# A change to a kernel

A Trainium2 kernel in raw Bass. Each change is traced through the code before it is run; then its result is given, and at the end why.

## The inputs

From the reference program:

~~~python
kernel_name = 'mk_xattn_ffn_d2_seqx_r8_496b78'
~~~

The reference program's inputs, by name, type and shape:

~~~text
x: float32 [64, 64, 256]
ctx_2048: float32 [64, 64, 256]
mask_BxS2_ik0: int32 [64, 64]
L0_xattn_W_q: float32 [64, 512]
L0_xattn_W_kv: float32 [64, 1024]
L0_xattn_W_out: float32 [512, 64]
L0_xattn_b_out: float32 [64]
L0_ffn_gate_w: float32 [16, 256]
L0_ffn_w1: float32 [16, 64, 256]
L0_ffn_w2: float32 [16, 256, 64]
L0_ffn_w3: float32 [16, 64, 256]
L0_ffn_ws_gate: float32 [256, 256]
L0_ffn_ws_up: float32 [256, 256]
L0_ffn_ws_down: float32 [256, 256]
L0_ffn_shared_gate_w: float32 [1, 256]
L1_xattn_Wq: float32 [256, 256]
L1_xattn_bq: float32 [256]
L1_xattn_Wk: float32 [256, 256]
L1_xattn_bk: float32 [256]
L1_xattn_Wv: float32 [256, 256]
L1_xattn_bv: float32 [256]
L1_xattn_Wo: float32 [256, 256]
L1_xattn_bo: float32 [256]
L1_xattn_ln_gamma: float32 [256]
L1_xattn_ln_beta: float32 [256]
L1_xattn_residual_scale: float32 []
L1_ffn_gate_w: float32 [32, 256]
L1_ffn_gate_b: float32 [32]
L1_ffn_w_gate: float32 [32, 256, 128]
L1_ffn_b_gate: float32 [32, 128]
L1_ffn_w_up: float32 [32, 256, 128]
L1_ffn_b_up: float32 [32, 128]
L1_ffn_w_down: float32 [32, 128, 256]
L1_ffn_b_down: float32 [32, 256]
~~~

## The kernel

This version passes the check below. Parts that the changes do not touch are left out, as marked.

~~~python
import concourse.bass as bass
from concourse import mybir
from contextlib import ExitStack
F32 = mybir.dt.float32
BF16 = mybir.dt.bfloat16
I32 = mybir.dt.int32
ALU = mybir.AluOpType
ACT = mybir.ActivationFunctionType
AX = mybir.AxisListType
P = 128
B, S, H = 64, 64, 256
T = B * S
NT = T // P
KT = H // P
EPS = 1e-5
A_HEADS = 8
# ... lines 17 to 38 stand in the diff
    def __call__(self, name, shape, dt=F32):
        words = 1
        for n in shape[1:]:
            words *= n
        first = self.used
        self.used += words
        view = self.whole[0:shape[0], first:first + words]
        if dt != F32:
            view = view.bitcast(dt)
        if len(shape) == 2:
            return view
        dims = dict(zip("abcdef", shape[1:]))
        return view.rearrange(f"p ({' '.join(dims)}) -> p {' '.join(dims)}", **dims)
class Stages:
    def __init__(self, ctx, nc, name, words):
        self.ctx, self.nc = ctx, nc
        self.semaphores = []
        ctx.callback(self.clear)
        self.arena = ctx.enter_context(nc.sbuf_tensor(f"{name}_arena", [P, words], F32))
        self.banks = ctx.enter_context(nc.psum_tensor(f"{name}_banks", [P, 8, 512], F32))
    def clear(self):
        self.nc.clear_and_free_semaphores(self.semaphores)
        self.nc.all_engine_barrier()
    def retire(self, count):
        self.nc.clear_and_free_semaphores(self.semaphores[:count])
        del self.semaphores[:count]
class Stage:
    def __init__(self, stages, name, arena=None):
        self.stages, self.nc, self.name = stages, stages.nc, name
        self.arena = stages.arena if arena is None else arena
        self.used = [0]
    def part(self, name):
        part = Stage(self.stages, name, self.arena)
        part.used = self.used
        return part
    def sbuf(self, name, shape, dt=F32):
        if dt != F32:
            return self.stages.ctx.enter_context(self.nc.sbuf_tensor(f"{self.name}_{name}", shape, dt))
        words = 1
        for n in shape[1:]:
            words *= n
        first = self.used[0]
        self.used[0] += words
        view = self.arena[0:shape[0], first:first + words]
        if len(shape) == 2:
            return view
        dims = dict(zip("abcdef", shape[1:]))
        return view.rearrange(f"p ({' '.join(dims)}) -> p {' '.join(dims)}", **dims)
    def bank(self, first, count=1):
        return self.stages.banks[:, first, :] if count == 1 else self.stages.banks[:, first:first + count, :]
    def sem(self, name):
# ... lines 90 to 139 stand in the diff
    ph = Stage(stages, "attn0")
    ph.used[0] = first
    x_sb, a_dup, b_dup, ctx_d, ident = sb["x"], sb["a_dup"], sb["b_dup"], sb["ctx_d"], sb["ident"]
    xn = ph.sbuf("xn", [P, 2, A_N])
    total = ph.sbuf("row_sum", [P, 1])
# ... lines 145 to 160 left out
    loaded = [ph.sem("tile_loaded0"), ph.sem("tile_loaded1")]
# ... lines 162 to 172 left out
    def done(eng, s, it, per, index):
        if isinstance(it, int):
            if it * per + index >= 0:
                eng.wait_ge(s, it * per + index + 1)
        else:
            eng.wait_ge(s, it * per + (index + 1))
# ... lines 179 to 184 left out
    def tile_loaded(eng, it, t):
        eng.wait_ge(loaded[t % 2], 32 * (t // 2 + 1))
    def rows_loaded(eng, t):
        eng.wait_ge(x_loaded[t % 3], 16 * (t // 3 + 1))
# ... lines 189 to 194 left out
    def _(sp):
        def load(it, t):
            tile = it * 2 + t
            for c in range(2):
                sp.dma_start(ctx_d[c * S:(c + 1) * S, t % 2, :, :],
                             ins["ctx"][bass.ds(tile * 2, 2), :, :].rearrange("b s n -> s b n"))\
                  .then_inc(loaded[t % 2], 16)
        def load_rows(t):
            sp.dma_start(x_sb[:, bass.ds(t, 1), :].rearrange("p a n -> p (a n)"),
# ... lines 204 to 212 stand in the diff
            step_done(sp, s_made, 0, 2 * TILE * t + 2 * TILE - 1)
            load(0, t + 2)
            if t + 3 < NT:
                load_rows(t + 3)
    @block.tensor
    def _(pe):
        def queries_values(it, p):
            t, c = p // TILE, p % TILE
            kt, part = c % KT, c // KT
# ... lines 222 to 233 stand in the diff
                                        b_dup[half, part * A_N:(part + 1) * A_N], start=True, stop=True)
            last.then_inc(qv_made, 1)
        def scores(it, n):
            p, b = n // 2, n % 2
            pair_done(pe, q_ready, it, p)
            step_done(pe, exp_ready, it, n - 2)
            for qt in range(2):
                for h in range(2):
                    half = slice(h * S, (h + 1) * S)
                    last = nc.tensor.matmul(ps_s[:, b, 2 * h + qt, :], q_sb[half, p % 2, b, qt * P:(qt + 1) * P],
                                            ctx_d[half, p // TILE % 2, b, :], start=True, stop=True)
            last.then_inc(s_made, 1)
        def transposes(it, n):
# ... lines 247 to 252 stand in the diff
                        half = slice(d * S, (d + 1) * S)
                        last = nc.tensor.transpose(ps_t[:, d, kt, c * S:(c + 1) * S],
                                                   prob[half, n % 4, c, kt * P:(kt + 1) * P], ident[half, half])
            last.then_inc(t_made, 1)
        def outputs(it, p):
# ... lines 258 to 262 left out
            for h in range(2):
                head = p % TILE * 2 + h
                for kt in range(KT):
                    for b in range(2):
                        last = nc.tensor.matmul(ps_qo[b * S:(b + 1) * S, 0, 0:A_N],
                                                vb[:, p // TILE % 2, kt, b, head * S:(head + 1) * S],
                                                prob_t[:, p % 2, b, kt, 2 * h:2 * h + 2, :],
                                                start=(h == 0 and kt == 0), stop=(h == 1 and kt == KT - 1))
            last.then_inc(o_made, 1)
        def period(it, r):
            if exists(it, r + 1):
# ... lines 274 to 279 stand in the diff
                transposes(it, 2 * r)
            if exists(it, r - 1):
                outputs(it, r - 1)
            if exists(it, r):
# ... lines 284 to 286 left out
    def _(act):
# ... lines 288 to 291 left out
        def copy_values(it, v):
            t, c = v // TILE, v % TILE
            kt, part = c % KT, c // KT
# ... lines 295 to 310 left out
        def norm_apply(it, t):
# ... lines 312 to 314 left out
            nc.scalar.activation(xn[:, t % 2, :], tile, ACT.Identity, bias=shift[:, 0:1], scale=rstd[:, 0:1])\
                .then_inc(xn_ready, 1)
        def exps(it, n):
            step_done(act, max_ready, it, n)
            step_done(act, t_made, it, n - 4)
            step_done(act, rsum_ready, it, n - 2)
            for c in range(4):
# ... lines 322 to 327 stand in the diff
                copy_values(it, r + 2)
            if r % TILE == 1 and exists(it, r + TILE - 1):
                norm_apply(it, r // TILE + 1)
            for b in range(2):
# ... lines 332 to 340 left out
    def _(dve):
# ... lines 342 to 349 left out
        def copy_transposed(it, n):
            step_done(dve, t_made, it, n)
            pair_done(dve, o_made, it, n // 2 - 2)
            nc.vector.tensor_copy(prob_t[:, n // 2 % 2, n % 2, :, :, :].rearrange("p k c (d s) -> p d (k c) s", d=2),
                                  ps_t[:, :, :, :].rearrange("p d k (c s) -> p d (k c) s", s=S)).then_inc(t_ready, 1)
        def residual(it, p):
            tile = x_sb[:, bass.ds(it * 2 + p // TILE, 1), :].rearrange("p a n -> p (a n)")
# ... lines 357 to 362 stand in the diff
                nc.vector.tensor_tensor(tile, ps_qo[:, 0, 0:A_N], tile, ALU.add).then_inc(x_ready, 1)
        def period(it, r):
            if exists(it, r + 1):
                maxima(it, 2 * r + 2)
# ... lines 367 to 370 left out
                reciprocals(it, 2 * r + 2)
            if exists(it, r - 1) and r < TOTAL:
                residual(it, r - 1)
            if exists(it, r):
# ... lines 375 to 380 stand in the diff
    def _(pool):
        def normalise(it, n):
            step_done(pool, rsum_ready, it, n)
            nc.gpsimd.tensor_tensor(prob[:, n % 4, :, :], prob[:, n % 4, :, :],
                                    rsum[:, n % 2, :].unsqueeze(2).to_broadcast([P, 4, A_N]),
                                    ALU.mult).then_inc(prob_ready, 1)
        def mean(it, t):
            tile_done(pool, total_ready, it, t)
            tile_done(pool, shift_ready, it, t - 1)
            nc.gpsimd.tensor_tensor(negmean[:, :], total[:, :], over_n[:, 0:1], ALU.mult).then_inc(mean_ready, 1)
        def inverse_deviation(it, t):
            tile_done(pool, squares_ready, it, t)
            tile_done(pool, rstd_ready, it, t - 1)
# ... lines 394 to 399 stand in the diff
            tile_done(pool, rstd_ready, it, t)
            nc.gpsimd.tensor_tensor(shift[:, :], negmean[:, :], rstd[:, :], ALU.mult).then_inc(shift_ready, 1)
# ... lines 402 to 407 stand in the diff
                mean(it, r // TILE + 2)
            if r % TILE == 0 and exists(it, r + TILE):
                inverse_deviation(it, r // TILE + 1)
                mean_shift(it, r // TILE + 1)
# ... lines 412 to 414 left out
    def finished(eng):
        pair_done(eng, x_ready, 0, TOTAL - 1)
    return ending[0], finished
# ... lines 418 to 423 left out
class Moe:
    def __init__(self, nc, name, experts, top, inner):
        self.name, self.E, self.K, self.I = name, experts, top, inner
        self.CAP = T + P
        self.NB = (T * top + experts * (P - 1)) // P + 1
        self.NB += -self.NB % 8
        self.spare = self.NB - T * top // P
        assert self.spare * P <= self.CAP
        rows = experts * self.CAP + self.spare * P
        self.rows_in = nc.dram_tensor(name + "_rows_in", (rows, RW), F32, kind="Internal").ap()
        self.by_token = nc.dram_tensor(name + "_by_token", (DUMP + P, H), F32, kind="Internal").ap()
    def tables(self, ctx, nc, views=None):
        def sbt(name, shape, dt):
            if views is not None and dt != BF16:
                return views(name, shape, dt)
            return ctx.enter_context(nc.sbuf_tensor(self.name + name, shape, dt))
        E, K = self.E, self.K
        self.place = sbt("_place", [P, NG, K, GT], I32)
        self.weight = sbt("_weight", [P, NG, K, GT], F32)
        self.chosen = sbt("_chosen", [P, NT, K], F32)
        self.iota = sbt("_iota", [P, GT * K, E], F32)
        self.region = sbt("_region", [P, GT, E], F32)
        self.total = sbt("_total", [P, E], BF16)
        self.block_expert = sbt("_block_expert", [1, self.NB], I32)
        self.block_row = sbt("_block_row", [1, self.NB], I32)
        self.pad_row = sbt("_pad_row", [1, E], I32)
def zero_operands(ph, block, nc, sb, w_down0, inner):
    zeroed = ph.sem("operands_zeroed")
    @block.vector
    def _(dve):
# ... lines 454 to 467 stand in the diff
        nc.gpsimd.memset(sb["zeros"][:, :], 0.0).then_inc(made, 1)
        nc.gpsimd.iota(sb["block_iota"][:, :], pattern=[[1, 256]], base=0, channel_multiplier=0,
                       allow_small_or_imprecise_dtypes=True).then_inc(made, 1)
        pool.wait_ge(made, 5)
        nc.gpsimd.affine_select(out=sb["before"][:, :], in_=sb["before"][:, :], compare_op=ALU.is_gt, fill=0.0,
                                base=0, pattern=[[1, P]], channel_multiplier=-1).then_inc(made, 1)
        nc.gpsimd.affine_select(out=sb["upto"][:, :], in_=sb["upto"][:, :], compare_op=ALU.is_ge, fill=0.0,
                                base=0, pattern=[[1, P]], channel_multiplier=-1).then_inc(made, 1)
        for m in moes:
            nc.gpsimd.iota(m.iota[:, :, :], pattern=[[0, GT * m.K], [1, m.E]], base=0, channel_multiplier=0,
                           allow_small_or_imprecise_dtypes=True).then_inc(made, 1)
            nc.gpsimd.iota(m.region[:, :, :], pattern=[[0, GT], [m.CAP, m.E]], base=0, channel_multiplier=0,
                           allow_small_or_imprecise_dtypes=True).then_inc(made, 1)
            nc.gpsimd.iota(m.place[:, :, :, :], pattern=[[GT * P * m.K, NG], [1, m.K], [P * m.K, GT]], base=0,
                           channel_multiplier=m.K).then_inc(made, 1)
            nc.gpsimd.memset(m.total[:, :], 0.0).then_inc(made, 1)
# ... lines 484 to 496 stand in the diff
class Tables:
    def __init__(self, ph, m, bias):
        E, NB = m.E, m.NB
        self.bias = bias
        self.first = ph.sbuf("first_blocks", [E, NB])
        self.of_block = ph.sbuf("expert_of_block", [E, NB])
        self.bias_made = ph.sem("block_bias_made")
        self.count = ph.sbuf("count", [E, 4])
        self.count_i = ph.sbuf("count_i", [E, 1], I32)
        self.blocks = ph.sbuf("blocks", [E, 1])
        self.below = ph.sbuf("below", [E, NB])
        self.row = ph.sbuf("row", [1, 3, NB])
        self.pe_done = ph.sem("tables_products")
        self.dve_done = ph.sem("tables_steps")
        self.tables_ready = ph.sem("tables_ready")
        self.padded = [ph.sem("padding_written0"), ph.sem("padding_written1")]
class Entered:
    def __init__(self, m, tb, later_written, later_count):
        self.m, self.tb, self.later_written, self.later_count = m, tb, later_written, later_count
    def tables(self, eng):
        eng.wait_ge(self.tb.dve_done, 9 if self.tb.bias is None else 12)
    def __call__(self, pool):
        self.tables(pool)
        if self.tb.bias is not None:
            pool.wait_ge(self.tb.bias_made, 2)
        for padding_written in self.tb.padded:
            pool.wait_ge(padding_written, 16 * (self.m.E // 2))
        pool.wait_ge(self.later_written, self.later_count)
def table_products(nc, sb, m, tb, ps):
    E, NB = m.E, m.NB
    def counts(pe):
        nc.tensor.matmul(ps[0][0:E, 0:1], m.total[:, :], sb["ones"][:, 0:1], start=True, stop=True)
        nc.tensor.matmul(ps[1][0:1, 0:E], sb["ones"][:, 0:1], m.total[:, :], start=True, stop=True).then_inc(tb.pe_done, 1)
    def ends(pe):
        pe.wait_ge(tb.dve_done, 4)
        nc.tensor.matmul(ps[2][0:E, 0:1], sb["upto"][0:E, 0:E], tb.blocks[:, :], start=True, stop=True).then_inc(tb.pe_done, 1)
    def blocks_below(pe):
        pe.wait_ge(tb.dve_done, 5)
        nc.tensor.matmul(ps[3][0:1, 0:NB], sb["onesf"][0:E, 0:1], tb.below[:, :], start=True, stop=True)
        nc.tensor.matmul(ps[3][0:1, 256:256 + NB], tb.blocks[:, :], tb.below[:, :], start=True, stop=True).then_inc(tb.pe_done, 1)
    return counts, ends, blocks_below
def table_steps(nc, sb, m, tb, ps):
    E, NB = m.E, m.NB
    count, count_i, blocks, below, row = tb.count, tb.count_i, tb.blocks, tb.below, tb.row
    pe_done, dve_done, tables_ready = tb.pe_done, tb.dve_done, tb.tables_ready
    def sizes(dve):
        dve.wait_ge(pe_done, 1)
        nc.vector.tensor_scalar(count[:, 0:1], ps[0][0:E, 0:1], float(P - 1), None, ALU.add).then_inc(dve_done, 1)
        nc.vector.tensor_tensor(m.pad_row[:, :], ps[1][0:1, 0:E], m.region[0:1, 0, :], ALU.add).then_inc(tables_ready, 1)
# ... lines 546 to 551 left out
    def blocks_before(dve):
        dve.wait_ge(pe_done, 2)
        nc.vector.tensor_copy(count[:, 1:2], ps[2][0:E, 0:1]).then_inc(tables_ready, 1)
        dve.wait_ge(tables_ready, 2)
        nc.vector.tensor_scalar(below[:, :], sb["block_iota"][0:E, 0:NB], count[:, 1:2], None, ALU.is_ge).then_inc(dve_done, 1)
    def rows(dve):
        dve.wait_ge(pe_done, 3)
        nc.vector.tensor_scalar(m.block_expert[:, :], ps[3][0:1, 0:NB], float(E - 1), None, ALU.min).then_inc(dve_done, 1)
        nc.vector.tensor_scalar(row[:, 0, :], ps[3][0:1, 0:NB], float(m.CAP), None, ALU.mult).then_inc(dve_done, 1)
        nc.vector.tensor_tensor(row[:, 1, :], sb["block_iota"][0:1, 0:NB], ps[3][0:1, 256:256 + NB], ALU.subtract).then_inc(dve_done, 1)
# ... lines 562 to 577 left out
    def _(act):
        pad(act, mybir.EngineType.Activation, 1)
    @block.sync
    def _(sp):
        pad(sp, mybir.EngineType.SP, 0)
        for s in tb.padded:
            sp.wait_ge(s, 16 * (E // 2))
def block_tables(block, nc, sb, m, tb, ps, counts_final):
    E, NB = m.E, m.NB
# ... lines 587 to 591 left out
    def _(pe):
        counts_final(pe)
        counts(pe)
        ends(pe)
        blocks_below(pe)
        if tb.bias is not None:
            pe.wait_ge(dve_done, 12)
            for u in range(2):
                last = nc.tensor.matmul(ps[0][0:m.I, u * 256:u * 256 + NB], tb.bias[:, u, :], tb.of_block[:, :], start=True, stop=True)
            last.then_inc(tb.bias_made, 1)
    @block.vector
    def _(dve):
        sizes(dve)
        blocks_before(dve)
        rows(dve)
        if tb.bias is not None:
            nc.vector.tensor_tensor(count[:, 2:3], count[:, 1:2], blocks[:, :], ALU.subtract).then_inc(dve_done, 1)
            dve.wait_ge(dve_done, 10)
            nc.vector.tensor_scalar(tb.first[:, :], sb["block_iota"][0:E, 0:NB], count[:, 2:3], None, ALU.is_ge).then_inc(dve_done, 1)
            dve.wait_ge(dve_done, 11)
            nc.vector.tensor_tensor(tb.of_block[:, :], tb.first[:, :], below[:, :], ALU.subtract).then_inc(dve_done, 1)
            dve.wait_ge(tb.bias_made, 1)
            nc.vector.tensor_copy(m.block_bias[:, :, :], ps[0][0:m.I, :].rearrange("p (u n) -> p u n", u=2)[:, :, 0:NB])\
                .then_inc(tb.bias_made, 1)
            dve.wait_ge(tb.bias_made, 2)
    table_pads(block, nc, sb, m, tb)
ALPHA, LIMIT = 1.702, 7.0
def experts(stages, block, nc, sb, m, w_gu, w_down, bias, entered):
    NB, I = m.NB, m.I
    HALVES = P // I
    BODY, RING, OUTS, TAILS = 6, 4, 8, 16
    ph = Stage(stages, f"{m.name}_experts")
# ... lines 624 to 626 left out
    gate = ph.sbuf("gate", [P, 2, 2 // HALVES, P])
# ... lines 628 to 655 left out
    def half(b):
# ... lines 657 to 659 left out
    def block_experts(engine_type):
        loaded = {}
        def of_pair(it, r):
            first = r // 2 * 2
# ... lines 664 to 670 left out
    def _(sp):
        top = m.E * m.CAP + (m.spare - 1) * P
        entered.tables(sp)
        def load(r):
            _, at = nc.values_load_multi_w_load_instructions(
                m.block_row[0:1, 2 * r:2 * r + 2], (mybir.EngineType.SP,), min_val=0,
                max_val=top, skip_runtime_bounds_check_because="block_tables makes rows of whole blocks")
            if r == 0:
                sp.wait_ge(opened, 1)
            if r >= BODY:
                sp.wait_ge(tails_kept, r - BODY + 1)
            for b in range(2):
                sp.dma_start(rows[:, r % BODY, b, :], m.rows_in[bass.ds(at[b], P), :]).then_inc(rows_loaded[r % BODY], 16)
        for r in range(NP):
            load(r)
# ... lines 686 to 804 left out
    def _(pool):
        for s in dict.fromkeys((x_made, x_ready, w_ready, gu_made, gate_ready, gu_used, function_ready, a_ready, y_made, y_ready)):
            pool.sem_inc(s, LD)
        entered(pool)
        pool.sem_inc(opened, 1)
        def store(it, r):
            done(pool, y_ready, it, r)
            pool.sem_inc(passed, 1)
            for b in range(2):
                place = dest[:, r % TAILS, b:b + 1].bitcast(I32)
                pool.indirect_dma_start(m.by_token, bass.IndirectOffsetOnAxis(ap=place, axis=0),
                                        outs[:, r % OUTS, b, :], None, bounds_check=T * m.K - 1, oob_is_err=False)\
                    .then_inc(rows_stored[r % OUTS], 16)
        for r in range(NP):
            store(0, r)
# ... lines 820 to 823 left out
class Routing:
    def __init__(self, ph, nc, sb, m, wg, bias):
        ph = ph.part(f"{m.name}_routing")
        E, K = m.E, m.K
        self.nc, self.sb, self.m, self.wg, self.bias = nc, sb, m, wg, bias
# ... lines 829 to 834 left out
        self.mask = ph.sbuf("mask", [P, GT, E], BF16)
# ... lines 836 to 840 left out
        self.ps = ph.bank(7)
# ... lines 842 to 848 left out
        self.steps = ph.sem("routing_steps")
# ... lines 850 to 868 left out
    def choose(self, dve, it, q, done):
        nc, m, K, E = self.nc, self.m, self.m.K, self.m.E
        done(dve, self.logits_made, it, q)
        ps = self.ps[:, 0:GT * self.W].rearrange("p (j e) -> p j e", j=GT)
# ... lines 873 to 921 left out
        nc, sb, m, E = self.nc, self.sb, self.m, self.m.E
# ... lines 923 to 925 left out
            nc.tensor.matmul(out, sb["before"][:, :], self.mask[:, j, :], start=True, stop=False)
# ... lines 927 to 980 left out
def shared_expert(stages, block, nc, sb, m, w, last_residual, finished, retired, later, later_written, written_before):
    ph = Stage(stages, "shared")
    DEPTH = 4
# ... lines 984 to 1018 left out
    def _(sp):
        sp.wait_ge(opened, 1)
        sp.wait_ge(later_written, written_before)
        for into, source in later:
            sp.dma_start(into, source).then_inc(later_written, 16)
# ... lines 1024 to 1194 left out
def norm_statistics(nc, dve, x_sb, it, q, stats, mv, vare, norm_steps, passed):
    base = it * 6 + 3 * q
    for j in range(GT):
        last = nc.vector.bn_stats(stats[:, j, :], x_sb[:, bass.ds((it * 2 + q) * GT + j, 1), :].rearrange("p a n -> p (a n)"))
# ... lines 1199 to 1202 left out
        last = nc.vector.bn_aggr(mv[:, j, :], stats[:, j, :])
# ... lines 1204 to 1209 left out
    nc.gpsimd.tensor_tensor(rstd[:, :], vare[:, :], sb["minus_half"][:, 0:1].to_broadcast([P, GT]), ALU.pow)\
# ... lines 1211 to 1215 left out
        last = nc.vector.tensor_scalar(xn[:, j, 0:H],
                                       x_sb[:, bass.ds((it * 2 + q) * GT + j, 1), :].rearrange("p a n -> p (a n)"),
                                       mv[:, j, 0:1], rstd[:, j:j + 1], ALU.subtract, ALU.mult)
    last.then_inc(xn_ready, 1)
C_HEADS = 16
C_DH = H // C_HEADS
C_HALF = C_HEADS // KT
VW = C_DH + 1
def attention1(stages, block, nc, ins, sb, before, before_stored, retired, m, w, region, later, later_written, written_before):
    ph = Stage(stages, "attn1")
    x_sb, ident = sb["x"], sb["ident"]
# ... lines 1227 to 1235 left out
    first = ph.used[0]
# ... lines 1237 to 1262 left out
    loaded = [ph.sem("ct_loaded0"), ph.sem("ct_loaded1")]
# ... lines 1264 to 1281 left out
    BODY = 2 * GT
# ... lines 1283 to 1437 left out
    def _(act):
# ... lines 1439 to 1458 left out
        def copy_values(it, r, u):
            use_done(act, bank_made, it, u)
            tdone(act, pv_made, it, r - 4)
            for b in range(2):
                half = slice(b * S, (b + 1) * S)
# ... lines 1464 to 1523 left out
    def _(dve):
# ... lines 1525 to 1547 left out
        def normalise(it, r):
            tdone(dve, pv_made, it, r)
            ps = ps_pv[:, 0:C_HALF * 2 * VW].rearrange("p (h b v) -> p h b v", h=C_HALF, b=2)
# ... lines 1551 to 1557 left out
        def delta_statistics(it, r):
            base = it * (3 * BODY) + 3 * r
# ... lines 1560 to 1569 left out
            nc.vector.tensor_scalar(vare_d[:, r % 2:r % 2 + 1], mv_d[:, r % 2, 1:2], w["rs"][:, 1:2], EPS,
                                    ALU.mult, ALU.add).then_inc(steps_d, 1)
# ... lines 1572 to 1624 left out
    def _(pool):
# ... lines 1626 to 1652 left out
            nc.gpsimd.tensor_tensor(rstd_d[:, r % 2:r % 2 + 1], vare_d[:, r % 2:r % 2 + 1], sb["minus_half"][:, :],
                                    ALU.pow).then_inc(rstd_d_ready, 1)
# ... lines 1655 to 1677 left out
        for r in range(FIRST + len(rounds)):
            step(0, r)
            for t in range((r + 3) * GT, min((r + 4) * GT, NT)):
                add_parts(t)
            if (r + 4) * GT == NT:
                pool.wait_ge(added_by_pool, NT - BY_DVE)
                rt.clear_tails(pool, xf)
        for q in range(NG - Routing.RING, NG):
            rt.mark_sent(pool, 0, q)
    def counts_final(pe):
        gdone(pe, rt.slots_ready, NG // 2 - 1, 1)
        gdone(pe, xft_ready, NG // 2 - 1, 1)
# ... lines 1690 to 1717 stand in the diff
        nc.vector.tensor_scalar(w["rs"][:, 0:1], rs[:, :], 0.0, 0.3, ALU.max, ALU.min).then_inc(steps, 1)
        nc.vector.tensor_copy(sb["masks"][:, :, 0], mask_i[:, :]).then_inc(masked, 1)
        dve.wait_ge(masked, 1)
        nc.vector.tensor_scalar(sb["masks"][:, :, 0], sb["masks"][:, :, 0], 0.5, None, ALU.is_gt).then_inc(masked, 1)
        dve.wait_ge(steps, 3)
        nc.vector.tensor_tensor(w["rs"][:, 1:2], w["rs"][:, 0:1], w["rs"][:, 0:1], ALU.mult).then_inc(steps, 1)
        nc.vector.tensor_scalar(w["gamma"][:, :], w["gamma"][:, :], w["rs"][:, 0:1], None, ALU.mult).then_inc(steps, 1)
        dve.wait_ge(masked, 2)
        nc.vector.tensor_scalar(sb["masks"][:, :, 1], sb["masks"][:, :, 0], 50.0, -50.0, ALU.mult, ALU.add)\
            .then_inc(masked, 1)
        dve.wait_ge(steps, 5)
# ... lines 1729 to 1746 stand in the diff
                                base=0, pattern=[[-C_DH, C_HALF]], channel_multiplier=1).then_inc(made, 1)
        pool.wait_ge(made, 2)
        nc.gpsimd.affine_select(out=head_mask[:, :], in_=head_mask[:, :], compare_op=ALU.is_gt, fill=0.0,
                                base=C_DH, pattern=[[C_DH, C_HALF]], channel_multiplier=-1).then_inc(made, 1)
        pool.wait_ge(made, 3)
        nc.gpsimd.tensor_tensor(w["strip_mask"][:, :], head_mask[:, 0:4], head_mask[:, 4:8], ALU.add).then_inc(made, 1)
        pool.wait_ge(made, 4)
def combine1(stages, block, nc, sb, m, out, region, all_stored):
    K, E, DEPTH = m.K, m.E, 8
    ph = Stage(stages, "combine1", region)
# ... lines 1757 to 1768 left out
    loaded = [ph.sem(f"rows_loaded{n}") for n in range(DEPTH)]
    paired, used = ph.sem("pairs_summed"), ph.sem("sums_used")
    stored = ph.sem("tiles_stored")
    @block.sync
    def _(sp):
        all_stored(sp)
        for t in range(NT):
            if t >= DEPTH:
                sp.wait_ge(paired, t - DEPTH + 1)
            sp.dma_start(got[:, t % DEPTH, :, :], m.by_token[t * P * K:(t + 1) * P * K, :].rearrange("(p k) h -> p k h", k=K))\
              .then_inc(loaded[t % DEPTH], 16)
    @block.tensor
    def _(pe):
# ... lines 1782 to 1787 left out
                last = nc.tensor.transpose(ps_t[0:E, j, :], by_expert[:, g % 2, j, :], sb["ident"][:, :])
            last.then_inc(we_t_made, 1)
        def sum_tile(t):
            pe.wait_ge(paired, t + 1)
            pe.wait_ge(we_t_ready, t // GT + 1)
            if t >= BANKS:
                pe.wait_ge(used, t - BANKS + 1)
            for c in range(2):
                nc.tensor.matmul(ps_sum[:, t % BANKS, 0:H], sb["ident"][:, :], pairs[:, t % RING, c, :],
                                 start=(c == 0), stop=False)
# ... lines 1798 to 1805 left out
    def _(act):
        act.wait_ge(cleared, 1)
        for g in range(NG):
            act.wait_ge(we_t_made, g + 1)
            if g > 1:
                act.wait_ge(summed, GT * (g - 1))
            nc.scalar.activation(by_expert_t[0:E, g % 2, :, :], ps_t[0:E, :, :], ACT.Copy).then_inc(we_t_ready, 1)
    @block.vector
    def _(dve):
        def expert_weights(g):
# ... lines 1816 to 1819 left out
            nc.vector.tensor_tensor(weighted[:, :, :, :], onehot[:, :, :, :],
                                    m.weight[:, g, :, :].rearrange("p k j -> p j k").unsqueeze(3)
                                    .to_broadcast([P, GT, K, E]), ALU.mult).then_inc(expert_steps, 1)
# ... lines 1823 to 1827 left out
        def add_pairs(t):
            dve.wait_ge(loaded[t % DEPTH], 16 * (t // DEPTH + 1))
# ... lines 1830 to 1833 left out
        def add_sum(t):
            dve.wait_ge(summed, t + 1)
            nc.vector.tensor_tensor(sb["x"][:, t, :], ps_sum[:, t % BANKS, 0:H], sb["x"][:, t, :], ALU.add).then_inc(used, 1)
# ... lines 1837 to 1846 left out
        dve.wait_ge(used, NT)
    @block.gpsimd
    def _(pool):
        for t in range(NT):
            pool.wait_ge(used, t + 1)
            pool.dma_start(out[t * P:(t + 1) * P, :], sb["x"][:, t, :]).then_inc(stored, 16)
        pool.wait_ge(stored, 16 * NT)
def build_program(nc, ins, out):
    with ExitStack() as ctx:
        def sbt(name, shape, dt=F32):
            return ctx.enter_context(nc.sbuf_tensor(name, shape, dt))
        m0 = Moe(nc, "l0", experts=16, top=2, inner=64)
        m1 = Moe(nc, "l1", experts=32, top=4, inner=128)
        sb = dict(x=sbt("x_sb", [P, NT, H]), ident=sbt("ident", [P, P]), minus_half=sbt("minus_half", [P, 1]),
                  onesf=sbt("onesf", [P, 1]), ones=sbt("ones", [P, P], BF16), before=sbt("before", [P, P], BF16),
                  upto=sbt("upto", [P, P]), zeros=sbt("zeros", [P, RW]), block_iota=sbt("block_iota", [P, 256]),
                  masks=sbt("masks", [P, NT, 2]), bias1=sbt("bias1", [m1.E, 2, m1.I]), b_down=sbt("b_down_sb", [P, H]),
                  b_out=sbt("b_out", [P, 1]))
        m1.tables(ctx, nc)
        m1.block_bias = sbt("l1_block_bias", [m1.I, 2, m1.NB])
        w1 = dict(gate=sbt("w1_gate", [P, KT, m1.E]), gate_b=sbt("w1_gate_b", [P, m1.E]),
# ... lines 1868 to 1871 left out
        w_down1 = sbt("w_down1", [P, m1.E, H])
        later_loaded = ctx.enter_context(nc.semaphore("later_loaded"))
        weights = sbt("weights", [P, m1.E * KT * 2 * m1.I])
        w_gu1 = weights[:, :].rearrange("p (e k n) -> p e k n", e=m1.E, k=KT)
        first = Views(weights)
        w_gu0 = first("w_gu0", [P, m0.E, KT, 2 * m0.I])
        w_down0 = first("w_down0", [P, 2, m0.E, H])
        w0 = dict(gate=first("w0_gate", [P, KT, m0.E + 1]), shared_in=first("w0_shared_in", [P, 2, KT, H]),
                  shared_out=first("w0_shared_out", [P, 2, H]))
        m0.tables(ctx, nc, first)
        assert first.used <= m1.E * KT * 2 * m1.I
        later = [(w0["gate"][:, :, :], ins["w0_gate"]), (w0["shared_in"][:, :, :, :], ins["shared_in"]),
                 (w0["shared_out"][:, :, :], ins["shared_out"]), (w_gu0[:, :, :, :], ins["w_gu0"]),
                 (w_down0[0:m0.I, 0, :, :], ins["w_down0"]), (w_down0[m0.I:P, 1, :, :], ins["w_down0"])]
        stages = Stages(ctx, nc, "layers", 13950)
        kept = Views(stages.arena)
# ... lines 1888 to 1909 stand in the diff
            first_stored = experts(stages, block, nc, sb, m0, w_gu0, w_down0, None, entered)
            entered = attention1(stages, block, nc, ins, sb, m0, first_stored, retired, m1, w1, w_gu1, pieces, later_loaded, written + 16)
            all_stored = experts(stages, block, nc, sb, m1, w_gu1, w_down1, m1.block_bias, entered)
            combine1(stages, block, nc, sb, m1, out, weights, all_stored)
# ... lines 1914 to 1945 left out
def kernel(**inputs):
# ... lines 1947 to 1950 left out
    arrays, ins = {}, {}
    for name, a in _layouts({n: np.asarray(a) for n, a in inputs.items()}).items():
        arrays["in_" + name] = np.ascontiguousarray(a)
        ins[name] = nc.dram_tensor("in_" + name, a.shape, mybir.dt.from_np(a.dtype), kind="ExternalInput").ap()
# ... lines 1955 to 1958 left out
~~~

## The check

Each version is built for the chip and then run in the instruction-level simulator with its race detector on. The run must end, and the outputs must be finite and agree with the reference within bounds. A version can fail by a data race, a semaphore race, a deadlock, NaN or inf, wrong values, a read of memory that it has not written, or a refusal by the build. The simulator fills memory that was never written with NaN and refuses most reads of bytes that still belong to an earlier tile.

## Change 1, to the kernel above

~~~diff
--- before.py
+++ after.py
@@ -17,22 +17,6 @@
 A_DH = 64
 A_N = H
 LEAD = 2
-class Phase:
-    def __init__(self, ctx, nc, name, views, banks):
-        self.ctx, self.nc, self.name = ctx, nc, name
-        self.views, self.banks = views, banks
-        self.semaphores = []
-        ctx.callback(self.clear)
-    def clear(self):
-        if self.semaphores:
-            self.nc.clear_and_free_semaphores(self.semaphores)
-            self.nc.all_engine_barrier()
-    def sbuf(self, name, shape, dt=F32):
-        return self.views(name, shape, dt)
-    def sem(self, name):
-        semaphore = self.nc.alloc_semaphore(f"{self.name}_{name}")
-        self.semaphores.append(semaphore)
-        return semaphore
 class Views:
     def __init__(self, whole):
         self.whole, self.used = whole, 0
@@ -90,50 +74,59 @@
         semaphore = self.nc.alloc_semaphore(f"{self.name}_{name}")
         self.stages.semaphores.append(semaphore)
         return semaphore
-def setup_attention_weights(ph, block, nc, ins, sb):
-    wq = ph.sbuf("wq_dup", [A_DH, A_HEADS, 2, S])
-    wk = ph.sbuf("wk_h", [A_DH, A_HEADS, S])
-    wv = ph.sbuf("wv_dup", [A_DH, A_HEADS, 2, S])
-    wo = ph.sbuf("wo_h", [A_DH, A_HEADS, S])
-    ps = ph.banks
-    weights_in = ph.sem("weights_in")
-    zeroed = ph.sem("zeroed")
-    folded = ph.sem("products")
-    copied = ph.sem("copied")
+class Fold:
+    def __init__(self, ph):
+        self.wq = ph.sbuf("wq_dup", [A_DH, A_HEADS, 2, S])
+        self.wk = ph.sbuf("wk_h", [A_DH, A_HEADS, S])
+        self.wv = ph.sbuf("wv_dup", [A_DH, A_HEADS, 2, S])
+        self.wo = ph.sbuf("wo_h", [A_DH, A_HEADS, S])
+        self.ps = ph.bank(0, 2)
+        self.queries_in, self.values_in = ph.sem("query_weights_in"), ph.sem("value_weights_in")
+        self.b_out_in = ph.sem("b_out_in")
+        self.ident_made = ph.sem("ident_made")
+        self.folded = ph.sem("products")
+        self.copied = ph.sem("copied")
+def setup_attention_weights(fold, block, nc, ins, sb):
+    wq, wk, wv, wo, ps = fold.wq, fold.wk, fold.wv, fold.wo, fold.ps
     @block.sync
     def _(sp):
+        sp.dma_start(wk[:, :, :], ins["wk"]).then_inc(fold.queries_in, 16)
         for c in range(2):
-            sp.dma_start(wq[:, :, c, :], ins["wq"]).then_inc(weights_in, 16)
-            sp.dma_start(wv[:, :, c, :], ins["wv"]).then_inc(weights_in, 16)
-            sp.dma_start(sb["b_out"][c * S:(c + 1) * S, :], ins["b_out"]).then_inc(weights_in, 16)
-        sp.dma_start(wk[:, :, :], ins["wk"]).then_inc(weights_in, 16)
-        sp.dma_start(wo[:, :, :], ins["wo"]).then_inc(weights_in, 16)
+            sp.dma_start(wq[:, :, c, :], ins["wq"]).then_inc(fold.queries_in, 16)
+    @block.scalar
+    def _(act):
+        act.dma_start(wo[:, :, :], ins["wo"]).then_inc(fold.values_in, 16)
+        for c in range(2):
+            act.dma_start(wv[:, :, c, :], ins["wv"]).then_inc(fold.values_in, 16)
     @block.gpsimd
     def _(pool):
-        pool.memset(sb["minus_half"][:, :], -0.5)
-        pool.memset(sb["onesf"][:, :], 1.0)
-        pool.memset(sb["ident"][:, :], 0.0).then_inc(zeroed, 1)
-        pool.wait_ge(zeroed, 1)
+        pool.memset(sb["minus_half"][:, :], -0.5).then_inc(fold.ident_made, 1)
+        pool.memset(sb["onesf"][:, :], 1.0).then_inc(fold.ident_made, 1)
+        pool.memset(sb["ident"][:, :], 0.0).then_inc(fold.ident_made, 1)
+        pool.wait_ge(fold.ident_made, 3)
         pool.affine_select(out=sb["ident"][:, :], in_=sb["ident"][:, :], compare_op=ALU.not_equal, fill=1.0,
-                           base=0, pattern=[[-1, P]], channel_multiplier=1).then_inc(zeroed, 1)
+                           base=0, pattern=[[-1, P]], channel_multiplier=1).then_inc(fold.ident_made, 1)
     @block.tensor
     def _(pe):
-        pe.wait_ge(weights_in, 16 * 8)
+        pe.wait_ge(fold.queries_in, 48)
         for h in range(A_HEADS):
-            nc.tensor.matmul(ps[:, 0, h * S:(h + 1) * S], wq[:, h, :, :].rearrange("d c s -> d (c s)"),
-                             wk[:, h, :], start=True, stop=True)
+            last = nc.tensor.matmul(ps[:, 0, h * S:(h + 1) * S],
+                                    wq[:, h, :, :].rearrange("d c s -> d (c s)"),
+                                    wk[:, h, :], start=True, stop=True)
+        last.then_inc(fold.folded, 1)
+        pe.wait_ge(fold.values_in, 48)
         for h in range(A_HEADS):
-            last = nc.tensor.matmul(ps[:, 1, h * S:(h + 1) * S], wv[:, h, :, :].rearrange("d c s -> d (c s)"),
+            last = nc.tensor.matmul(ps[:, 1, h * S:(h + 1) * S],
+                                    wv[:, h, :, :].rearrange("d c s -> d (c s)"),
                                     wo[:, h, :], start=True, stop=True)
-        last.then_inc(folded, 1)
+        last.then_inc(fold.folded, 1)
     @block.vector
     def _(dve):
-        dve.wait_ge(folded, 1)
-        nc.vector.tensor_scalar(sb["a_dup"][:, :], ps[:, 0, :], float(A_DH) ** -0.5, None, ALU.mult).then_inc(copied, 1)
-        nc.vector.tensor_copy(sb["b_dup"][:, :], ps[:, 1, :]).then_inc(copied, 1)
-        dve.wait_ge(copied, 2)
-        dve.wait_ge(weights_in, 16 * 8)
-def attention0(stages, block, first, nc, ins, sb, scratch, later=(), later_written=None):
+        dve.wait_ge(fold.folded, 1)
+        nc.vector.tensor_scalar(sb["a_dup"][:, :], ps[:, 0, :], float(A_DH) ** -0.5, None, ALU.mult).then_inc(fold.copied, 1)
+        dve.wait_ge(fold.folded, 2)
+        nc.vector.tensor_copy(sb["b_dup"][:, :], ps[:, 1, :]).then_inc(fold.copied, 1)
+def attention0(stages, block, first, nc, ins, sb, scratch, fold, setup1, constants, later=(), later_written=None):
     TILE = 4
     TOTAL = NT * TILE
     BODY = 2 * TILE
@@ -204,9 +197,12 @@
                          ins["x"][bass.ds(t * P, P), :]).then_inc(x_loaded[t % 3], 16)
         load_rows(0)
         load(0, 0)
+        for half in range(2):
+            sp.dma_start(sb["b_out"][half * S:(half + 1) * S, :], ins["b_out"]).then_inc(fold.b_out_in, 16)
         load_rows(1)
         load(0, 1)
         load_rows(2)
+        constants.loads(sp)
         for into, source in later:
             sp.dma_start(into, source).then_inc(later_written, 16)
         for t in range(NT - 2):
@@ -222,12 +218,16 @@
             if c == 0:
                 tile_done(pe, xn_ready, it, t)
                 tile_loaded(pe, it, t)
+            if p == 0:
+                pe.wait_ge(fold.copied, 1)
             pair_done(pe, v_ready, it, p - 1)
             pair_done(pe, x_ready, it, p - 4)
             for b in range(2):
                 half = slice(b * S, (b + 1) * S)
                 nc.tensor.matmul(ps_qo[:, b, A_N:2 * A_N], a_dup[half, c * P:(c + 1) * P],
                                  xn[half, t % 2, :], start=True, stop=True)
+            if p == 0:
+                pe.wait_ge(fold.copied, 2)
             for b in range(2):
                 half = slice(b * S, (b + 1) * S)
                 last = nc.tensor.matmul(ps_qo[:, b, 0:A_N], ctx_d[half, t % 2, b, kt * P:(kt + 1) * P],
@@ -247,6 +247,9 @@
             step_done(pe, prob_ready, it, n)
             step_done(pe, t_ready, it, n - 1)
             pe.sem_inc(passed, 1)
+            if n == 0:
+                pe.wait_ge(fold.ident_made, 4)
+                setup1.bias_used(pe)
             for c in range(4):
                 for kt in range(KT):
                     for d in range(2):
@@ -274,6 +277,8 @@
                 scores(it, 2 * r + 2)
             if exists(it, r + 2):
                 queries_values(it, r + 2)
+            if r == -2:
+                setup1.bias_product(pe)
             if exists(it, r + 1):
                 scores(it, 2 * r + 3)
             if exists(it, r):
@@ -322,6 +327,7 @@
                 last = nc.scalar.activation(prob[:, n % 4, c, :], ps_s[:, n % 2, c, :], ACT.Exp,
                                             bias=negmax[:, n % 2, c:c + 1], accum_out=sums[:, n % 2, c:c + 1])
             last.then_inc(exp_ready, 1)
+        setup1.loads(act)
         def period(it, r):
             if exists(it, r + 2):
                 copy_queries(it, r + 2)
@@ -357,6 +363,7 @@
             pair_done(dve, o_made, it, p)
             pair_done(dve, x_ready, it, p - 1)
             if p % TILE == TILE - 1:
+                dve.wait_ge(fold.b_out_in, 32)
                 nc.vector.scalar_tensor_tensor(out=tile, in0=ps_qo[:, 0, 0:A_N], scalar=sb["b_out"][:, 0:1], in1=tile,
                                                op0=ALU.add, op1=ALU.add).then_inc(x_ready, 1)
             else:
@@ -375,6 +382,8 @@
                 copy_transposed(it, 2 * r + 1)
             if exists(it, r + 1):
                 reciprocals(it, 2 * r + 3)
+        setup1.steps_of(dve)
+        constants.bias(dve)
         run(dve, period)
         ending.append(lambda: residual(0, TOTAL - 1))
     @block.gpsimd
@@ -394,6 +403,7 @@
             nc.gpsimd.tensor_scalar(vare[:, :], squares[:, :], 1.0 / A_N, EPS, ALU.mult, ALU.add).then_inc(vare_ready, 1)
             tile_done(pool, vare_ready, it, t)
             tile_done(pool, xn_ready, it, t - 1)
+            pool.wait_ge(fold.ident_made, 4)
             nc.gpsimd.tensor_tensor(rstd[:, :], vare[:, :], sb["minus_half"][:, :], ALU.pow)\
                 .then_inc(rstd_ready, 1)
         def mean_shift(it, t):
@@ -402,6 +412,9 @@
         nc.gpsimd.memset(over_n[:, :], -1.0 / A_N).then_inc(over_n_set, 1)
         pool.wait_ge(over_n_set, 1)
         def period(it, r):
+            if r == -1:
+                setup1.masks_of(pool)
+                constants.tables(pool)
             if exists(it, r + 1):
                 normalise(it, 2 * r + 2)
             if r % TILE == 3 and exists(it, r + TILE + 1):
@@ -454,14 +467,14 @@
         nc.vector.memset(sb["b_down"][:, :], 0.0).then_inc(zeroed, 1)
         nc.vector.memset(w_down0[inner:P, 0, :, :], 0.0).then_inc(zeroed, 1)
         nc.vector.memset(w_down0[0:inner, 1, :, :], 0.0).then_inc(zeroed, 1)
-        dve.wait_ge(zeroed, 3)
     return zeroed
-def setup_constants(ph, block, nc, ins, sb, moes, zeroed):
-    m0, m1 = moes
-    made = ph.sem("constants_made")
-    bias_in, bias_raised = ph.sem("bias_loaded"), ph.sem("bias_raised")
-    @block.gpsimd
-    def _(pool):
+class Constants:
+    def __init__(self, ph, nc, ins, sb, moes, zeroed):
+        self.nc, self.ins, self.sb, self.moes, self.zeroed = nc, ins, sb, moes, zeroed
+        self.made = ph.sem("constants_made")
+        self.bias_in, self.bias_raised = ph.sem("bias_loaded"), ph.sem("bias_raised")
+    def tables(self, pool):
+        nc, sb, moes, made = self.nc, self.sb, self.moes, self.made
         nc.gpsimd.memset(sb["ones"][:, :], 1.0).then_inc(made, 1)
         nc.gpsimd.memset(sb["before"][:, :], 1.0).then_inc(made, 1)
         nc.gpsimd.memset(sb["upto"][:, :], 1.0).then_inc(made, 1)
@@ -484,13 +497,12 @@
         nc.gpsimd.iota(sb["zeros"][:, DEST:DEST + 1].bitcast(I32), pattern=[[0, 1]], base=DUMP,
                        channel_multiplier=1).then_inc(made, 1)
         pool.wait_ge(made, 8 + 4 * len(moes))
-    @block.vector
-    def _(dve):
+    def bias(self, dve):
+        nc, sb, bias_in, bias_raised = self.nc, self.sb, self.bias_in, self.bias_raised
         dve.wait_ge(bias_in, 32)
         nc.vector.tensor_scalar(sb["bias1"][:, 1, :], sb["bias1"][:, 1, :], 1.0, None, ALU.add).then_inc(bias_raised, 1)
-        dve.wait_ge(bias_raised, 1)
-    @block.sync
-    def _(sp):
+    def loads(self, sp):
+        ins, sb, m1, bias_in, zeroed = self.ins, self.sb, self.moes[1], self.bias_in, self.zeroed
         sp.dma_start(sb["bias1"][:, :, :], ins["bias_gu1"].rearrange("e (u n) -> e u n", u=2)).then_inc(bias_in, 16)
         sp.wait_ge(zeroed, 1)
         sp.dma_start(sb["b_down"][0:m1.E, :], ins["b_down1"]).then_inc(bias_in, 16)
@@ -1690,28 +1702,31 @@
         tdone(pe, clip_ready, NG // 2 - 1, BODY - 1)
     block_tables(block, nc, sb, m, tb, [ps_x[:, 0, :], ps_x[:, 1, :], ps_s[:, 0, :], ps_s[:, 1, :]], counts_final)
     return Entered(m, tb, later_written, written_before + 16 * len(later))
-def setup_attention1(ph, block, nc, ins, sb, w):
-    mask_i = ph.sbuf("mask_i", [P, NT], I32)
-    rs = ph.sbuf("rs_in", [P, 1])
-    bv = ph.sbuf("bv_in", [P, KT])
-    bv_wide = ph.sbuf("bv_wide", [P, KT, P])
-    ps_b = ph.banks[:, 0, :]
-    bias_made = ph.sem("bias_made")
-    loaded, steps, masked = ph.sem("weights_loaded"), ph.sem("scale_steps"), ph.sem("mask_steps")
-    names = ("q", "k", "v", "o", "gate")
-    @block.sync
-    def _(sp):
-        for n in names:
-            sp.dma_start(w[n][:, :, :], ins["w_" + n]).then_inc(loaded, 16)
+class SetupAttention1:
+    def __init__(self, ph, nc, ins, sb, w):
+        self.nc, self.ins, self.sb, self.w = nc, ins, sb, w
+        self.mask_i = ph.sbuf("mask_i", [P, NT], I32)
+        self.rs = ph.sbuf("rs_in", [P, 1])
+        self.bv = ph.sbuf("bv_in", [P, KT])
+        self.bv_wide = ph.sbuf("bv_wide", [P, KT, P])
+        self.ps_b = ph.bank(5)
+        self.bias_made = ph.sem("bias_made")
+        self.loaded, self.steps, self.masked = ph.sem("weights_loaded"), ph.sem("scale_steps"), ph.sem("mask_steps")
+        self.made = ph.sem("head_mask_made")
+    def loads(self, act):
+        ins, sb, w, loaded = self.ins, self.sb, self.w, self.loaded
+        for n in ("q", "k", "v", "o", "gate"):
+            act.dma_start(w[n][:, :, :], ins["w_" + n]).then_inc(loaded, 16)
         for n in ("bq", "bk"):
-            sp.dma_start(w[n][:, :], ins[n]).then_inc(loaded, 16)
-        sp.dma_start(bv[:, :], ins["bv"]).then_inc(loaded, 16)
+            act.dma_start(w[n][:, :], ins[n]).then_inc(loaded, 16)
+        act.dma_start(self.bv[:, :], ins["bv"]).then_inc(loaded, 16)
         for n in ("bo", "beta", "gamma", "gate_b"):
-            sp.dma_start(w[n][:, :], ins[n].broadcast_to([P, w[n].shape[1]])).then_inc(loaded, 16)
-        sp.dma_start(rs[:, :], ins["rs"].broadcast_to([P, 1])).then_inc(loaded, 16)
-        sp.dma_start(mask_i[:, :], ins["mask"]).then_inc(loaded, 16)
-    @block.vector
-    def _(dve):
+            act.dma_start(w[n][:, :], ins[n].broadcast_to([P, w[n].shape[1]])).then_inc(loaded, 16)
+        act.dma_start(self.rs[:, :], ins["rs"].broadcast_to([P, 1])).then_inc(loaded, 16)
+        act.dma_start(self.mask_i[:, :], ins["mask"]).then_inc(loaded, 16)
+    def steps_of(self, dve):
+        nc, sb, w, loaded, steps, masked = self.nc, self.sb, self.w, self.loaded, self.steps, self.masked
+        bv, bv_wide, rs, mask_i, ps_b, bias_made = self.bv, self.bv_wide, self.rs, self.mask_i, self.ps_b, self.bias_made
         dve.wait_ge(loaded, 16 * 14)
         nc.vector.tensor_copy(bv_wide[:, :, :], bv[:, :].unsqueeze(2).to_broadcast([P, KT, P])).then_inc(steps, 1)
         nc.vector.tensor_scalar(w["bq"][:, :], w["bq"][:, :], C_DH ** -0.5, None, ALU.mult).then_inc(steps, 1)
@@ -1729,18 +1744,19 @@
         dve.wait_ge(masked, 3)
         dve.wait_ge(bias_made, 1)
         nc.vector.tensor_tensor(w["bo"][:, :], ps_b[:, 0:H], w["bo"][:, :], ALU.add).then_inc(steps, 1)
-        dve.wait_ge(steps, 6)
-    @block.tensor
-    def _(pe):
+    def bias_product(self, pe):
+        nc, w, loaded, steps, ps_b, bv_wide, bias_made = (self.nc, self.w, self.loaded, self.steps, self.ps_b, self.bv_wide,
+                                                          self.bias_made)
         pe.wait_ge(loaded, 16 * 14)
         pe.wait_ge(steps, 1)
         for kt in range(KT):
             last = nc.tensor.matmul(ps_b[:, 0:H], bv_wide[:, kt, :], w["o"][:, kt, :], start=(kt == 0), stop=(kt == KT - 1))
         last.then_inc(bias_made, 1)
-    @block.gpsimd
-    def _(pool):
+    def bias_used(self, pe):
+        pe.wait_ge(self.steps, 6)
+    def masks_of(self, pool):
+        nc, w, made = self.nc, self.w, self.made
         head_mask = w["head_mask"]
-        made = ph.sem("head_mask_made")
         nc.gpsimd.memset(head_mask[:, :], 1.0).then_inc(made, 1)
         pool.wait_ge(made, 1)
         nc.gpsimd.affine_select(out=head_mask[:, :], in_=head_mask[:, :], compare_op=ALU.is_ge, fill=0.0,
@@ -1888,22 +1904,21 @@
         kept.used = 5600
         sb.update(a_dup=kept("a_dup", [P, A_HEADS * S]), b_dup=kept("b_dup", [P, A_HEADS * S]),
                   ctx_d=kept("ctx_d", [P, 2, 2, A_N]))
-        with ExitStack() as setup:
-            temporary = Views(stages.arena)
-            phases = [Phase(setup, nc, name, temporary, stages.banks[:, 2 * n:2 * n + 2, :])
-                      for n, name in enumerate(("fold", "setup1", "constants"))]
-            block = setup.enter_context(nc.Block())
-            zeroed = zero_operands(phases[0], block, nc, sb, w_down0, m0.I)
-            setup_attention_weights(phases[0], block, nc, ins, sb)
-            setup_attention1(phases[1], block, nc, ins, sb, w1)
-            setup_constants(phases[2], block, nc, ins, sb, (m0, m1), zeroed)
         later += [(m.rows_in[m.E * m.CAP:m.E * m.CAP + m.spare * P, :].rearrange("(c p) h -> p c h", p=P),
                    sb["zeros"][:, :].unsqueeze(1).to_broadcast([P, m.spare, RW])) for m in (m0, m1)]
         written = 16 * len(later)
         part = 2
         pieces = [(w_gu1[:, c:c + part, :, :], ins["w_gu1"][:, c:c + part, :, :]) for c in range(0, m1.E, part)]
         with nc.Block() as block:
-            last_residual, finished = attention0(stages, block, kept.used, nc, ins, sb, w_down1, later, later_loaded)
+            temporary = Stage(stages, "setup")
+            fold = Fold(temporary.part("fold"))
+            setup1 = SetupAttention1(temporary.part("setup1"), nc, ins, sb, w1)
+            zeroed = zero_operands(temporary, block, nc, sb, w_down0, m0.I)
+            constants = Constants(temporary.part("constants"), nc, ins, sb, (m0, m1), zeroed)
+            assert temporary.used[0] <= 5600
+            setup_attention_weights(fold, block, nc, ins, sb)
+            last_residual, finished = attention0(stages, block, kept.used, nc, ins, sb, w_down1, fold, setup1, constants, later,
+                                                 later_loaded)
             attention_semaphores = len(stages.semaphores)
             entered = shared_expert(stages, block, nc, sb, m0, w0, last_residual, finished, attention_semaphores, ((w_down1[:, :, :], ins["w_down1"]),), later_loaded, written)
             retired = len(stages.semaphores)
~~~

### Trace

1. Hunks in order.
- `Phase` is removed; its users become `Stage` parts.
- `setup_attention_weights` is split into `Fold`: semaphores `queries_in`, `values_in`, `ident_made`, `folded`, `copied`, banks 0 and 1, and weights loaded from SP and ACT.
- attention0's SP stream gains the `b_out` loads and `constants.loads(sp)` in front of the `later` DMAs.
- PE gains waits on `copied`, `ident_made` and `steps`, plus `bias_product` at r == -2.
- ACT gains `setup1.loads(act)`. DVE gains a `b_out_in` wait, `steps_of` and `constants.bias`.
- Pool gains an `ident_made` wait, and `masks_of` and `constants.tables` at r == -1.
- `zero_operands` loses its last wait.
- `Constants` and `SetupAttention1` become classes whose methods run inside attention0; `ps_b` is bank 5.
- `build_program` drops the separate setup block. All of this now runs in the same block as attention0.

2. Fold loads. `wk` and two `wq` halves give 3 x 16 = 48 on `queries_in`, matching `pe.wait_ge(fold.queries_in, 48)`. `wo` and two `wv` halves give 48 on `values_in`. Both waits ask for the whole sum, so no partial count can meet them. `folded` rises to 1 after the query products and to 2 after the value products, and DVE waits 1 and then 2. These counts close.

3. Identity. Three memsets raise `ident_made` to 3, Pool waits 3, and the affine_select makes it 4. The first transpose has `if n == 0: pe.wait_ge(fold.ident_made, 4)`, and the power has the same wait before it reads `minus_half`. Closed by those lines.

4. Do the fold copies precede the first use of `a_dup` and `b_dup`? At p == 0 PE waits `copied` 1, then runs matmuls that read `a_dup`. It then waits `copied` 2 before the matmuls that read `b_dup`. The operands are ordered.

PSUM is less plain. The p == 0 matmuls between the two waits write `ps_qo[:, b, A_N:2 * A_N]` for b = 0 and 1, while DVE may still be reading fold bank 1 for `b_dup`. If `ps_qo` is banks 0 and 1, that would be a PE write beside a DVE read in one bank, which the Trainium skill's PSUM page names a collision. The lines giving `ps_qo` its banks are left out, so this stays open.

5. `setup1`. ACT issues 5 + 2 + 1 + 4 + 1 + 1 = 14 DMAs, and 16 * 14 is the wait on DVE and PE. `steps_of` waits for `bias_made`, which PE raises at r == -2 after `queries_values(it, 0)`.

Is there a cycle? That call needs `xn_ready` from ACT's `norm_apply`, which needs `shift` and `rstd` from Pool and `total` and `squares`. DVE's printed functions are maxima, copies, reciprocals and residuals, with no row statistics. The producers of `total` and `squares` are in omitted lines, so nothing printed makes DVE part of that chain. PE needs `copied` 2, which DVE gives before `steps_of`. No cycle shows.

6. `bias_used`. `steps` counts 6 when `bo` has been added from bank 5, and PE waits for it before the first transpose. The placement of that wait suggests `ps_t` includes bank 5. Closed for the transposes by `pe.wait_ge(self.steps, 6)`.

7. `b_out`. Two DMAs make `b_out_in` 32, and DVE waits 32 before the only printed read, at p % 4 == 3. Closed.

8. `bias1` and `b_down`. SP loads `bias1`, waits `zeroed` 1 (the b_down memset is the first increment and DVE runs in order), then loads `b_down`. DVE waits `bias_in` 32 before raising `bias1`. Removing `dve.wait_ge(zeroed, 3)` leaves the two `w_down0` memsets at partitions inner..127 of plane 0 and 0..inner-1 of plane 1. The later DMAs write the opposite partitions, so those bytes are disjoint.

9. Arena space. The setup pieces lie in words 0 to 5600, held by `assert temporary.used[0] <= 5600`. attention0 starts at `kept.used`, above them. They do not overlap.

10. `sb["zeros"]`. Who writes it, and who reads it? The writers are in `Constants.tables`: `nc.gpsimd.memset(sb["zeros"][:, :], 0.0).then_inc(made, 1)` and the iota into `sb["zeros"][:, DEST:DEST + 1]`. The method ends with `pool.wait_ge(made, 8 + 4 * len(moes))`, that is 16, and this wait holds Pool alone.

Among the readers are the last two entries of `later`, whose source is `sb["zeros"][:, :].unsqueeze(1).to_broadcast(...)`. SP issues them in the loop `for into, source in later: sp.dma_start(into, source).then_inc(later_written, 16)`.

11. What orders SP behind Pool here? Before the change, the setup block closed before attention0's block opened, so Pool's writes came first. Now both run in one block. SP runs `load_rows(0)`, `load(0, 0)`, two `b_out` loads, `load_rows(1)`, `load(0, 1)`, `load_rows(2)`, then `constants.loads(sp)`, then the eight entries of `later`.

Its only printed wait on that path is `sp.wait_ge(zeroed, 1)`, a DVE semaphore. The hunk shows `loads` whole: bias1, the wait, b_down. Nothing waits on `made`. The `step_done(sp, s_made, ...)` wait comes only in the tile loop after `later`.

12. Which way does timing fall? Pool reaches `constants.tables` at period r == -1, after `masks_of` and any earlier statistics work. SP issues its stream after one short memset. The DMA can therefore read `zeros` before the memset, while nothing has written it, and Pool's memset and iota then write bytes that the DMA may still be reading. Whatever the timing, no semaphore joins the two accesses.

13. Remaining places. The other tables (`ones`, `before`, `upto`, iotas) are used by the routing after attention, mostly on other engines. Their ordering against `made` would have to come through later Pool increments, whose lines are mostly omitted. They add nothing needed for the finding.

14. Weighing. Certain on every schedule is the unordered pair: Pool's writes of `sb["zeros"]` against SP's DMA reads of it. The possible bank 1 overlap in step 4 is of the same kind. An unwritten read is a consequence of the same missing order and the nearest rival report. The forecast is a data race on `zeros`.

Verdict before the run: it fails with a data race (chance of passing: 4 in 100).

### Result

The version failed with a data race.

~~~text
RaceCondition: Single-core race (core 0)
WRITE(zeros) without proper synchronization with prior op READ(zeros) that updates later_loaded to 112, but this WRITE only waited on later_loaded >= 0. The prior op is SDMA packets on HWDGE queue of SP (qSPDynamicHW) engines 0,1,2,3,4,5,6,7,8,9,10,11,12,13,14,15 (#20 on engine 0).
Prior Instruction I-120 :  SP DMACopy out=[dt.float32@l0_rows_in_set+18382848:[[272, 128], [34816, 16], [1, 272]]] in=[dt.float32@zeros_set:[[272, 128], [0, 16], [1, 272]]] queue=qSPDynamicHW mode=Copy oob_is_err=True cce_op=AluOpType.bypass single_packet=False ant_dge_precooked=True  update:S[later_loaded]+=16
Current Instruction I-14126 :  PL Memset out=[dt.float32@zeros_set:[[272, 128], [1, 272]]] mode=Const constant=0  update:S[constants_constants_made]++1
  F
~~~

## Trying a fix

Steps 10 and 11 found this fault. `I-14126` is Pool's `zeros` memset raising `constants_made`; `I-120` is SP's broadcast read into `l0_rows_in`, raising `later_loaded` to 112. SP needs a wait for all 16 `made` increments before its `later` loop.

~~~diff
--- before.py
+++ after.py
@@ -507,4 +507,5 @@
         sp.wait_ge(zeroed, 1)
         sp.dma_start(sb["b_down"][0:m1.E, :], ins["b_down1"]).then_inc(bias_in, 16)
+        sp.wait_ge(self.made, 8 + 4 * len(self.moes))
 class Tables:
     def __init__(self, ph, m, bias):
~~~

The printed increments are 8 plus 4 for each of two layers, so 16 covers both writers of `zeros`. SP has already issued tiles 0 and 1, row tile 2 and the bias loads when it waits. Pool's printed work before r == -1 concerns tile 0 only, so no cycle shows. Left-out lines could hide one, and a bank 1 overlap in the fold could still appear. Chance of passing: 85 in 100.

The patched version passed the check.

The pass confirms that SP's wait on `made` orders the reads of `zeros` after the memset and the iota, and that it closes no cycle in the simulator; the patched version was not run on a chip. This cures the fault. The wait also holds back the six entries of `later` that do not read `zeros`, and the tile loads behind them. A wait inside the loop, in front of the last two entries, would be narrower.

## Why change 1 failed

A DMA that reads what another engine writes needs an order behind those writes at its issue: a wait on the issuing engine that covers them, directly or through a chain of waits, or a barrier. The rule comes from the code and the message; the Trainium skill's architecture page says that engines synchronise only through semaphores. Before the change the setup's own `nc.Block()` closed before attention0's block opened, and that protected these lines. A chip would be harmed: the spare rows could take stale bytes in place of zeros and dump destinations (not run).

The trace in hindsight. The forecast was right, and steps 10 and 11 decided it. Step 12 left the order of events open; in the failing run the read came first and the memset second. Step 4 rested on left-out lines for the banks of `ps_qo`, and the failing run stopped without settling it; the patched version keeps those lines and passed, which settles it for the checker, not for the chip. Step 13 rested on omitted lines too. Step 9 was false for one piece: `mask_i` is I32, and `Stage.sbuf` gives any dtype but F32 an `sbuf_tensor` of its own, so it lies outside the arena and the assert does not count it; the fault does not depend on this. Step 5's cycle check leaned on the omitted producers of `total` and `squares`; the patched version's pass shows no hang in the simulator.

To carry over. When a separate setup block is merged into the block that uses its results, take each DMA source written by another engine and find a wait on the issuing engine for the writer's semaphore, or a chain of waits or a barrier that leads back to the write; a wait on the writer's own engine does not by itself order the reader.
